# A change to a kernel

A Trainium2 kernel in raw Bass. Each change is traced through the code before it is run; then its result is given, and at the end why.

## The inputs

From the reference program:

~~~python
kernel_name = 'mk_vit_tower_cls_d2_tok_img768_r4_f3ec01'
~~~

The reference program's inputs, by name, type and shape:

~~~text
x: float32 [16, 3, 96, 96]
cls_tok: float32 [1, 1, 192]
L0_tok_W_proj: float32 [192, 768]
L0_tok_b_proj: float32 [192]
L0_attn_w_qkv: float32 [576, 192]
L0_attn_b_qkv: float32 [576]
L0_attn_w_proj: float32 [192, 192]
L0_attn_b_proj: float32 [192]
L0_ffn_gate_w: float32 [192, 4]
L0_ffn_gate_b: float32 [4]
L0_ffn_gate_center: float32 [4]
L0_ffn_w1: float32 [4, 192, 768]
L0_ffn_b1: float32 [4, 768]
L0_ffn_w2: float32 [4, 768, 192]
L0_ffn_b2: float32 [4, 192]
L1_attn_w_qkv: float32 [192, 576]
L1_attn_w_proj: float32 [192, 192]
L1_attn_b_proj: float32 [192]
L1_ffn_scale: float32 [192]
L1_ffn_gate_w: float32 [16, 192]
L1_ffn_gate_b: float32 [16]
L1_ffn_w1: float32 [16, 192, 384]
L1_ffn_b1: float32 [16, 384]
L1_ffn_w2: float32 [16, 192, 192]
L1_ffn_b2: float32 [16, 192]
~~~

## The kernel

This version passes the check below. Parts that the changes do not touch are left out, as marked.

~~~python
from contextlib import ExitStack
import concourse.bass as bass
from concourse import mybir
F32 = mybir.dt.float32
F32R = mybir.dt.float32r
ALU = mybir.AluOpType
ACT = mybir.ActivationFunctionType
AX_X = mybir.AxisListType.X
P = 128
IMAGES = 16
PATCH = 16
SIDE = 6
CHANNELS = 3
EMBED = 192
REST = EMBED - P
SEQ = SIDE * SIDE + 1
TOKENS = IMAGES * SEQ
HALF = TOKENS // 2
HALF_IMAGES = IMAGES // 2
TILES = (TOKENS + P - 1) // P
LAST = TOKENS - (TILES - 1) * P
PATCH_CHUNKS = CHANNELS * PATCH * PATCH // P
HEADS = 12
HEAD = EMBED // HEADS
HEADS_A = P // HEAD
# ... lines 26 to 33 left out
CHUNKS0 = HIDDEN0 // P
EXPERTS1 = 16
TOP = 4
PAIRS = EXPERTS1 // 2
UNITS = 3
# ... lines 39 to 46 left out
LATE = dict(b1=EXPERTS0 * CHUNKS0, pair_b1=PAIRS * 2 * UNITS, gate_b=EXPERTS0, center=EXPERTS0,
# ... lines 48 to 51 left out
    at, out = 0, {}
# ... lines 53 to 56 left out
EARLY_AT, EARLY_N = places(EARLY)
LATE_AT, LATE_N = places(LATE)
# ... lines 59 to 69 left out
def vit_tower(nc, x, w_embed, start, early, late, mult, att0, att1, ffn0, ffn1, out):
    ctx = ExitStack()
    with ctx:
# ... lines 73 to 94 left out
        def sem(name):
            return ctx.enter_context(nc.semaphore(name))
        h = keep("h", [P, TILES, EMBED])
        n = keep("n", [P, TILES, EMBED])
        x_hi = keep("x_hi", [P, TOKENS], F32R)
        x_lo = keep("x_lo", [P, TOKENS], F32R)
        x_rest = keep("x_rest", [P, TOKENS], F32R)
        ce = keep("ce", [P, EARLY_N])
        cl = keep("cl", [P, LATE_N])
# ... lines 104 to 106 left out
        stats = keep("stats", [P, TILES, 6])
        moments = keep("moments", [P, TILES, 2])
        spread = keep("spread", [P, TILES])
        spread2 = keep("spread2", [P, TILES])
        factor = keep("factor", [P, TILES])
        shift = keep("shift", [P, TILES])
        score_rows = keep("score_rows", [EXPERTS1, TOKENS])
        rstd = keep("rstd", [P, TILES])
# ... lines 115 to 129 left out
        lin_b1 = keep("lin_b1", [P, PAIRS * 2 * UNITS])
# ... lines 131 to 138 left out
        w_raw, px_raw = placed(r_raw, ("w_raw", [P, PATCH_CHUNKS, EMBED], F32),
                               ("px_raw", [P, PATCH_CHUNKS, TOKENS], F32))
        w_split, px_hi, px_lo = placed(r_split, ("w_split", [P, 2, PATCH_CHUNKS, EMBED], F32R),
                                       ("px_hi", [P, PATCH_CHUNKS, TOKENS], F32R),
                                       ("px_lo", [P, PATCH_CHUNKS, TOKENS], F32R))
        (start_rows,) = placed(r_work, ("start_rows", [P, TILES, EMBED], F32))
        (a0_raw,) = placed(r_att_raw, ("a0_raw", [P, ATT0_N], F32))
        (a1_raw,) = placed(r_att_raw, ("a1_raw", [P, ATT1_N], F32))
        (y,) = placed(r_att_raw, ("y", [P, TILES, EMBED], F32))
        (a0,) = placed(r_att_w, ("a0", [P, 2, ATT0_N], F32R))
# ... lines 149 to 151 left out
        (f0,) = placed(r_split, ("f0", [P, 2, 2, FFN0_N], F32R))
# ... lines 153 to 165 left out
        glu, act1, lin, prod, hid1, hid1_hi, hid1_lo = placed(
            r_work, ("glu", [P, 2, TOKENS], F32), ("act1", [P, 2, TOKENS], F32),
            ("lin", [P, 2, TOKENS], F32), ("prod", [P, TOKENS], F32), ("hid1", [P, 2, TOKENS], F32),
# ... lines 169 to 171 left out
        ps = ctx.enter_context(nc.psum_tensor("ps", [P, 8, 512], F32))
        def cut(tensor, at, name):
            return tensor[:, at[name][0]:at[name][1]]
        ident = cut(ce, EARLY_AT, "ident")
        def rows_of(t):
            return P if t < TILES - 1 else LAST
        def halves(ap):
            return ap.rearrange("p (a c) -> p a c", a=2)
        def token_out(t):
            return ps[0:rows_of(t), t // 2, (t % 2) * EMBED:(t % 2 + 1) * EMBED]
# ... lines 182 to 189 stand in the diff
        early_in, late_in, mult_in, att0_in, att1_in = (
            sem(s) for s in ("early_in", "late_in", "mult_in", "att0_in", "att1_in"))
        px_in = [sem(f"px_in{c}") for c in range(PATCH_CHUNKS)]
        f0_in = [sem(f"f0_in{i}") for i in range(2)]
        f1_in = [sem(f"f1_in{i}") for i in range(2)]
        start_in, out_done = sem("start_in"), sem("out_done")
        px_hi_ready, px_lo_ready, embed_done = sem("px_hi_ready"), sem("px_lo_ready"), sem("embed_done")
        blank_ready, h_blank = sem("blank_ready"), sem("h_blank")
        mult_hi_ready, mult_lo_ready = sem("mult_hi_ready"), sem("mult_lo_ready")
        att_hi_ready, att_lo_ready, att1_hi_ready = sem("att_hi_ready"), sem("att_lo_ready"), sem("att1_hi_ready")
        ones_ready = sem("ones_ready")
# ... lines 201 to 206 stand in the diff
        A = []
        for layer in range(2):
            A.append({s: sem(f"{s}{layer}") for s in (
                "qk_done", "qk_read", "x3_act", "x3_dve", "k_ready", "q_ready", "keys_act", "keys_pool",
                "v_done", "v_ready", "s_done", "max_ready", "s_read", "p_ready", "pt_done", "pt_ready",
                "o_done", "div_ready", "o_ready", "ot_done", "ot_hi", "ot_lo", "proj_done")})
        last_added = sem("last_added")
        rows_done, rows_ready = sem("rows_done"), sem("rows_ready")
        gate0_done, s0_raw, s0_ready, top0_ready, pick0_ready, left0_ready, chosen_ready = (
            sem(s) for s in ("gate0_done", "s0_raw", "s0_ready", "top0_ready", "pick0_ready", "left0_ready", "chosen_ready"))
        f0_hi_ready, f0_lo_ready, up0_done, hid0_ready, hid0_hi_ready, hid0_lo_ready, down0_done, y0_added, b2_added = (
            sem(s) for s in ("f0_hi_ready", "f0_lo_ready", "up0_done", "hid0_ready", "hid0_hi_ready",
                             "hid0_lo_ready", "down0_done", "y0_added", "b2_added"))
        gate1_done, s1_ready, top1_ready, pick1_ready, left1_ready, among_ready, gap_ready, exp_ready, weigh_ready, gsum_ready, grec_ready, gate_ready = (
            sem(s) for s in ("gate1_done", "s1_ready", "top1_ready", "pick1_ready", "left1_ready", "among_ready",
                             "gap_ready", "exp_ready", "weigh_ready", "gsum_ready", "grec_ready", "gate_ready"))
        gt_done, gt_hi, gt_lo, lin_b1_ready = sem("gt_done"), sem("gt_hi"), sem("gt_lo"), sem("lin_b1_ready")
        up1_hi, up1_lo, down1_hi, down1_lo = sem("up1_hi"), sem("up1_lo"), sem("down1_hi"), sem("down1_lo")
        glu_done, lin_done, bc_done, bc_ready, glu_ready, lin_read, lin_ready, act1_ready, prod_ready, hid1_ready, hid1_hi_ready, hid1_lo_ready, down1_done = (
            sem(s) for s in ("glu_done", "lin_done", "bc_done", "bc_ready", "glu_ready", "lin_read", "lin_ready", "act1_ready",
                             "prod_ready", "hid1_ready", "hid1_hi_ready", "hid1_lo_ready", "down1_done"))
        result_ready = sem("result_ready")
        block = ctx.enter_context(nc.Block())
        @block.sync
        def _(sp):
            for c in range(PATCH_CHUNKS):
                if c < 2:
# ... lines 234 to 242 stand in the diff
                if e == 0:
                    sp.wait_ge(px_lo_ready, PATCH_CHUNKS + 2)
                if e >= 2:
                    sp.wait_ge(f0_lo_ready, e - 1)
                sp.dma_start(f0_raw[:, e % 2, :], ffn0[e]).then_inc(f0_in[e % 2], 16)
                if e == 1:
                    sp.wait_ge(att_lo_ready, 1)
                    sp.dma_start(a1_raw[:], att1).then_inc(att1_in, 16)
            sp.wait_ge(f0_lo_ready, EXPERTS0)
            for q in range(2):
                sp.dma_start(f1_raw[:, q, :], ffn1[q]).then_inc(f1_in[q], 16)
            with sp.Fori(1, PAIRS // 2) as i:
                for q in range(2):
                    sp.wait_ge(down1_lo, i * 2 + (q - 1))
                    sp.dma_start(f1_raw[:, q, :], ffn1[bass.ds(i * 2 + q, 1)].rearrange("a p c -> (a p) c")
                                 ).then_inc(f1_in[q], 16)
            for k in range(2):
                sp.wait_ge(result_ready, k + 1)
                sp.dma_start(out[k * 2 * P:(k + 1) * 2 * P, :].rearrange("(t p) c -> p t c", p=P), n[:, 2 * k:2 * k + 2, :]
                             ).then_inc(out_done, 16)
            sp.wait_ge(result_ready, 3)
            sp.dma_start(out[4 * P:TOKENS, :], n[0:LAST, 4, :]).then_inc(out_done, 16)
            sp.wait_ge(out_done, 48)
        @block.gpsimd
        def _(pool):
            def power(stage):
                for k, (lo, hi) in enumerate(PARTS):
                    if stage == 3:
                        pool.wait_ge(spread2_ready, k + 1)
                        pool.tensor_tensor(factor[:, lo:hi], spread2[:, lo:hi], minus_half[:, lo:hi], ALU.pow).then_inc(factor_ready, 1)
                    pool.wait_ge(spread_ready, len(PARTS) * stage + k + 1)
                    pool.tensor_tensor(rstd[:, lo:hi], spread[:, lo:hi], minus_half[:, lo:hi], ALU.pow).then_inc(rstd_ready, 1)
            def bias_rows(stage, bias):
                pool.wait_ge(n_ready, TILES * (stage + 1))
                pool.tensor_tensor(h[:], h[:], bias.unsqueeze(1).broadcast_to([P, TILES, EMBED]),
                                   ALU.add).then_inc(h_biased, 1)
            def keys_rest(layer):
                s = A[layer]
                pool.wait_ge(s["k_ready"], 2)
                for b in range(0, IMAGES, HALF_IMAGES):
                    kk = k_b[:, b * SEQ:(b + HALF_IMAGES) * SEQ].rearrange("p (b k) -> p b k", k=SEQ)
                    pool.tensor_tensor(
                        kb_b[:, b:b + HALF_IMAGES, :, :],
                        kk.unsqueeze(2).broadcast_to([REST, HALF_IMAGES, HEADS_B, SEQ]),
                        cut(ce, EARLY_AT, "head")[0:REST, 0:HEADS_B].unsqueeze(1).unsqueeze(3)
                        .broadcast_to([REST, HALF_IMAGES, HEADS_B, SEQ]),
                        ALU.mult).then_inc(s["keys_pool"], 1)
            def split(raw, hi, lo, hi_sem, hi_count, lo_sem):
                pool.tensor_tensor(hi, raw, one[:, 0:1].broadcast_to(list(raw.shape)), ALU.mult).then_inc(hi_sem, 1)
                pool.wait_ge(hi_sem, hi_count)
                pool.tensor_tensor(lo, raw, hi.bitcast(F32), ALU.subtract).then_inc(lo_sem, 1)
            pool.memset(minus_half[:], -0.5).then_inc(blank_ready, 1)
            pool.memset(one[:], 1.0).then_inc(blank_ready, 1)
            for t in (qz_a, qz_b):
                pool.memset(t[:], 0.0).then_inc(blank_ready, 1)
            for t in (s0, s1, pick0, pick1):
                pool.memset(t[:], EMPTY).then_inc(blank_ready, 1)
            pool.memset(gate_t[:].bitcast(F32), 0.0).then_inc(blank_ready, 1)
            pool.wait_ge(early_in, 16)
            trio = cut(ce, EARLY_AT, "trio")[0:STACK].rearrange("p (j d) -> p j d", d=HEAD)[:, :, 0:1]
            pool.tensor_copy(vb[:, :, :, TRIO * HEAD:].rearrange("p b g j -> p (b g) j"),
# ... lines 304 to 311 stand in the diff
            pool.wait_ge(mult_hi_ready, 1)
            pool.tensor_tensor(cm_lo[:], cm_raw[:, 0:MULT_SPLIT], cm_hi[:, 0:MULT_SPLIT].bitcast(F32),
                               ALU.subtract).then_inc(mult_lo_ready, 1)
            for e in range(EXPERTS0):
                pool.wait_ge(f0_in[e % 2], 16 * (e // 2 + 1))
                if e == 0:
                    pool.wait_ge(embed_done, 3)
                if e == 1:
                    pool.wait_ge(A[0]["v_done"], HALF_IMAGES)
                if e >= 2:
                    pool.wait_ge(down0_done, CHUNKS0 * (e - 1))
                split(f0_raw[:, e % 2, :], f0[:, e % 2, 0, :], f0[:, e % 2, 1, :], f0_hi_ready, e + 1, f0_lo_ready)
# ... lines 324 to 327 left out
            split(a1_raw[:], a1[:, 0, :], a1[:, 1, :], att1_hi_ready, 1, att_lo_ready)
            power(2)
            bias_rows(2, cut(cl, LATE_AT, "bproj1"))
            keys_rest(1)
            pool.wait_ge(down0_done, EXPERTS0 * CHUNKS0)
            def split_pair(q, i):
                first = isinstance(i, int)
                pool.wait_ge(f1_in[q], 16 if first else i * 16 + 16)
                if not first:
                    pool.wait_ge(lin_done, i * (2 * UNITS) + UNITS * (q - 1))
                split(f1_raw[:, q, 0:UP1_N], up1[:, q, 0, :], up1[:, q, 1, :], up1_hi,
                      q + 1 if first else i * 2 + (q + 1), up1_lo)
                if not first:
                    pool.wait_ge(down1_done, i * (2 * UNITS) + UNITS * (q - 1))
                split(f1_raw[:, q, UP1_N:], down1[:, q, 0, :], down1[:, q, 1, :], down1_hi,
                      q + 1 if first else i * 2 + (q + 1), down1_lo)
# ... lines 344 to 353 left out
        def _(pe):
            def mm(o, lhs, rhs, start, stop):
                return pe.matmul(o, lhs, rhs, start=start, stop=stop, skip_group_check=True)
            def turn_rows(stage):
                if stage == 0:
# ... lines 359 to 371 stand in the diff
                        pe.wait_ge(ready, 2 + t)
                    passes = features(t * P, rows_of(t))
                    for k, (stat, c, part) in enumerate(passes):
                        at = chunk_at[c]
                        last = mm(token_out(t), stat, w[:, part, at:at + EMBED], k == 0, k == len(passes) - 1)
                    if t % 2 or t == TILES - 1:
                        last.then_inc(signal, 1)
            def attention(layer, w, chunk, units):
                s = A[layer]
                stage = 2 * layer
                pe.wait_ge(att_lo_ready, layer + 1)
                def queries_keys(u):
# ... lines 384 to 392 stand in the diff
                def image_values(i):
                    if i >= 2:
                        pe.wait_ge(s["v_ready"], i - 1)
                    for j in range(2):
# ... lines 397 to 409 left out
                def scores(g):
# ... lines 411 to 419 left out
                    if layer:
                        far, same = cut(cm_hi, MULT_AT, "far"), cut(cm_hi, MULT_AT, "same")
                        mm(ps[0:m, bank, 0:HEADS * SEQ], same[0:SEQ, 0:m], far[0:SEQ, :], True, False)
                    for j, b in enumerate(group):
# ... lines 424 to 426 left out
                        done = mm(ps[0:m, bank, HEADS_A * SEQ:HEADS * SEQ], qz_b[:, b, 0:m],
                                  kb_b[:, b, :, :].rearrange("p h k -> p (h k)"), False, last)
                    done.then_inc(s["s_done"], 1)
# ... lines 430 to 475 left out
                        values(g - 2)
                turn_outputs(2)
                turn_outputs(3)
                rows_product(w, (2 * chunk, 2 * chunk + EMBED), s["ot_lo"], s["proj_done"])
# ... lines 480 to 487 stand in the diff
            def turn_scores(layer, experts, signal):
                pe.wait_ge(rows_ready, 2 * (layer + 1))
                for t in range(TILES):
                    m = rows_of(t)
# ... lines 492 to 512 stand in the diff
            turn_rows(1)
            gates(1, "gate", EXPERTS0)
            def up0(u):
                e, c = divmod(u, CHUNKS0)
# ... lines 517 to 520 left out
                for hf in range(2):
                    for k, (mov, ch, part) in enumerate(features(hf * HALF, HALF)):
                        at = ch * HIDDEN0 + c * P
                        last = mm(ps[:, 3 + 2 * (u % 2) + hf, 0:HALF], f0[:, e % 2, part, at:at + P], mov, k == 0, k == 4)
                last.then_inc(up0_done, 1)
# ... lines 526 to 536 stand in the diff
                if u < units0:
                    up0(u)
                if u == 0:
                    turn_scores(0, EXPERTS0, gate0_done)
                if u >= 2:
# ... lines 542 to 556 left out
            def broadcast_gate(q, expert, hf, pair):
# ... lines 558 to 562 left out
                mm(ps[:, 7, 0:HALF], pick, gate_t[0:GATE_ROWS, hf * HALF:(hf + 1) * HALF], True, True).then_inc(bc_done, 1)
            def up1_unit(q, col, bank, signal):
                for hf in range(2):
                    for k, (mov, ch, part) in enumerate(features(hf * HALF, HALF)):
                        at = ch * 2 * UNITS * P + col * P
                        last = mm(ps[:, bank + hf, 0:HALF], up1[:, q, part, at:at + P], mov, k == 0, k == 4)
                last.then_inc(signal, 1)
            def down1_unit(slot, count, stop):
# ... lines 571 to 573 left out
                down(hid1_hi[:, slot, :], hid1_lo[:, slot, :], down1[:, q, 0, at:at + EMBED],
                     down1[:, q, 1, at:at + EMBED], False, stop,
                     signal=sums_done if stop else None).then_inc(down1_done, 1)
            def two_pairs(i):
                first = isinstance(i, int)
                for slot in range(2 * UNITS):
# ... lines 580 to 584 left out
                    if not (first and slot == 0):
                        pe.wait_ge(glu_ready, unit)
                    up1_unit(q, u, 3, glu_done)
                    if first and slot == 0:
                        turn_scores(1, EXPERTS1, gate1_done)
                    elif first and slot == 1:
                        pass
                    elif first and slot == 2:
                        pe.wait_ge(gt_lo, 2)
                        broadcast_gate(q, 0, 0, pair)
                    elif not (first and slot == 0) and u < 2:
                        broadcast_gate(q, u, 0, pair)
                    if not (first and slot == 0):
                        pe.wait_ge(lin_read, unit)
# ... lines 599 to 609 left out
                    if not (first and slot < UNITS):
# ... lines 611 to 620 left out
        def _(act):
            def copy(o, i):
                return act.activation(o, i, ACT.Copy)
            def load_table(function):
                act.activation(table_sink[:], one[:], function)
            def feature_hi(stage):
                for k, (bank, lo, hi) in enumerate(TURNED):
                    act.wait_ge(turned, 4 * stage + k + 1)
                    m, dst = (REST, x_rest) if k % 2 else (P, x_hi)
                    copy(dst[0:m, lo:hi], ps[0:m, bank, 0:hi - lo]).then_inc(x_hi_ready, 1)
            def attention(layer):
                s = A[layer]
                act.wait_ge(x_lo_ready, 8 * layer + 4)
                for dst, src in ((x3_hi, x_hi), (x3_rest, x_rest)):
# ... lines 635 to 637 left out
                for hd in range(HEADS_A):
                    act.activation(kb_a[:, :, hd, :], k_a[:].rearrange("p (b k) -> p b k", k=SEQ), ACT.Copy,
                                   scale=ce[:, EARLY_AT["head"][0] + hd:EARLY_AT["head"][0] + hd + 1]).then_inc(s["keys_act"], 1)
                def soften(g):
                    m = SEQ * len(GROUPS[g])
                    act.wait_ge(s["s_read"], g + 1)
                    act.activation(probs[0:m, g % 2], probs[0:m, g % 2], ACT.Exp, scale=SCALE).then_inc(s["p_ready"], 1)
# ... lines 645 to 657 left out
                for k in range(4):
# ... lines 659 to 661 left out
                    dst = (x_rest if rest else x_hi)[0:m, hf * HALF:(hf + 1) * HALF]
                    src = ps[0:m, 3 + 2 * rest + hf, 0:HALF]
                    if layer:
                        copy(dst, src).then_inc(s["ot_hi"], 1)
                    else:
                        at = EARLY_AT["bv"][0] + rest
                        act.activation(dst, src, ACT.Identity, bias=ce[0:m, at:at + 1]).then_inc(s["ot_hi"], 1)
            def keep_rows(layer, experts):
# ... lines 670 to 687 stand in the diff
            load_table(ACT.Gelu)
            keep_rows(0, EXPERTS0)
            act.wait_ge(late_in, 16)
            for u in range(EXPERTS0 * CHUNKS0):
                act.wait_ge(up0_done, u + 1)
                if u >= 2:
                    act.wait_ge(hid0_lo_ready, u - 1)
                act.activation(halves(hid0[:, u % 2, :]), ps[:, 3 + 2 * (u % 2):5 + 2 * (u % 2), 0:HALF], ACT.Gelu,
# ... lines 696 to 706 stand in the diff
            def turned_gates():
                act.wait_ge(blank_ready, 9)
                act.wait_ge(gt_done, 1)
                copy(gate_t[0:EXPERTS1, 0:4 * P], ps[0:EXPERTS1, 0, 0:4 * P]).then_inc(gt_hi, 1)
                copy(gate_t[0:EXPERTS1, 4 * P:], ps[0:EXPERTS1, 1, 0:LAST]).then_inc(gt_hi, 1)
            def two_pairs(i):
                first = isinstance(i, int)
                for slot in range(2 * UNITS):
# ... lines 715 to 717 left out
                    def keep_gate(expert, hf):
                        act.wait_ge(bc_done, pair * 4 + (2 * expert + hf + 1))
                        cols, mix = slice(hf * HALF, (hf + 1) * HALF), slice(expert * REST, (expert + 1) * REST)
                        if hf == 0 and not (first and q == 0):
                            act.wait_ge(hid1_ready, pair * UNITS - (2 - expert))
                        copy(gate_bc[:, expert, cols], ps[:, 7, 0:HALF])
                        copy(gate_bc[mix, 2 + q, cols], ps[mix, 7, 0:HALF]).then_inc(bc_ready, 1)
                    def swish():
                        act.wait_ge(glu_ready, unit + 1)
                        if not (first and slot < 2):
                            act.wait_ge(prod_ready, unit - 1)
                        act.activation(act1[:, slot % 2, :], glu[:, slot % 2, :], ACT.Gelu_apprx_sigmoid).then_inc(act1_ready, 1)
                    def linear():
                        act.wait_ge(lin_done, unit + 1)
                        if not (first and slot < 2):
                            act.wait_ge(prod_ready, unit - 1)
                        at = UNITS + q * 2 * UNITS + u
                        column = lin_b1[:, at:at + 1] if first else lin_b1[:, bass.ds(i * (4 * UNITS) + at, 1)]
# ... lines 736 to 752 stand in the diff
                    else:
                        if u < 2:
                            keep_gate(u, 0)
                        swish()
                        linear()
                        if u < 2:
                            keep_gate(u, 1)
                        hidden_hi((slot - 1) % (2 * UNITS), unit, first)
            def hidden_hi(slot, count, free):
                act.wait_ge(hid1_ready, count)
# ... lines 763 to 769 stand in the diff
            hidden_hi(2 * UNITS - 1, UNITS * PAIRS, False)
        @block.vector
        def _(dve):
            sub, add, mult = ALU.subtract, ALU.add, ALU.mult
            def tt(o, a, b, op):
# ... lines 775 to 819 stand in the diff
            def bank_rows(tensor, k):
                if k == 2:
                    return tensor[0:LAST, TILES - 1, :]
                return tensor[:, 2 * k:2 * k + 2, :].rearrange("p t c -> p (t c)")
            def bank_sums(k):
                return last_out if k == 2 else ps[:, k, 0:2 * EMBED]
            def feature_lo(stage):
                for k, (bank, lo, hi) in enumerate(TURNED):
                    dve.wait_ge(x_hi_ready, 4 * stage + k + 1)
                    m = REST if k % 2 else P
                    hi_part = (x_rest if k % 2 else x_hi)[0:m, lo:hi]
                    dst = x_rest[REST:P, lo:hi] if k % 2 else x_lo[:, lo:hi]
                    tt(dst, ps[0:m, bank, 0:hi - lo], hi_part.bitcast(F32), sub).then_inc(x_lo_ready, 1)
# ... lines 833 to 839 left out
            def attention(layer):
                s = A[layer]
                dve.wait_ge(x_lo_ready, 8 * layer + 4)
                dve.tensor_copy(x3_lo[:].rearrange("p b (r k) -> p b r k", r=TRIO), thrice(x_lo[:])).then_inc(s["x3_dve"], 1)
                def keep_values():
                    trio = cut(ce, EARLY_AT, "trio")[0:STACK]
                    for i in range(HALF_IMAGES):
                        dve.wait_ge(s["v_done"], i + 1)
                        tt(vb[:, 2 * i:2 * i + 2, :, 0:TRIO * HEAD].rearrange("p b g c -> p (b g) c"),
                           ps[0:STACK, 7 * (1 - i % 2), 0:2 * EMBED].rearrange("p (g c) -> p g c", c=TRIO * HEAD),
                           trio.unsqueeze(1).broadcast_to([STACK, 2 * TRIOS, TRIO * HEAD]), mult).then_inc(s["v_ready"], 1)
                if layer == 0:
                    cos = cut(ce, EARLY_AT, "cos").unsqueeze(1).broadcast_to([P, 2, HALF])
                    sin = cut(ce, EARLY_AT, "sin").unsqueeze(1).broadcast_to([P, 2, HALF])
                    def rotate(p):
# ... lines 855 to 858 left out
                        for k, (dst, table) in enumerate(((turn1, cos), (turn2, sin))):
                            u = 2 * p + k
                            dve.wait_ge(s["qk_done"], u + 1)
                            dve.scalar_tensor_tensor(
                                out=halves(dst[:]), in0=ps[:, 3 + 2 * k:5 + 2 * k, 0:HALF],
                                scalar=ce[:, EARLY_AT["bqk"][0] + u:EARLY_AT["bqk"][0] + u + 1], in1=table,
                                op0=add, op1=mult).then_inc(s["qk_read"], 1)
                        dve.wait_ge(s["qk_read"], 2 * p + 2)
                    dve.wait_ge(blank_ready, 9)
                    rotate(0)
                    tt(k_a[:], turn1[:], turn2[:], add).then_inc(s["k_ready"], 1)
                    rotate(1)
                    tt(k_b[:], turn1[REST:P, :], turn2[REST:P, :], add).then_inc(s["k_ready"], 1)
                    for hf in range(2):
                        for b, g, e in ((hf * 8, 2, 3), (hf * 8 + 6, 1, 2)):
                            tt(diagonal(qz_b, b, g, e), place(turn1[0:REST, :], b, g, e), place(turn2[0:REST, :], b, g, e), add
                               ).then_inc(s["q_ready"], 1)
                    rotate(2)
                    for hf in range(2):
                        for b, g, e in ((hf * 8, 2, 3), (hf * 8 + 6, 1, 2)):
                            tt(diagonal(qz_a, b, g, e), place(turn1[:], b, g, e), place(turn2[:], b, g, e), add
                               ).then_inc(s["q_ready"], 1)
                else:
                    dve.wait_ge(s["qk_done"], 1)
                    dve.tensor_copy(halves(k_a[:]), ps[:, 3:5, 0:HALF]).then_inc(s["k_ready"], 1)
                    dve.wait_ge(s["qk_done"], 2)
                    dve.tensor_copy(halves(k_b[:]), ps[REST:P, 5:7, 0:HALF]).then_inc(s["k_ready"], 1)
# ... lines 886 to 895 left out
                def center(g):
# ... lines 897 to 903 left out
                    tt(probs[0:m, g % 2], sc, o_max[0:m, g % 2, :].unsqueeze(2).broadcast_to([m, HEADS, SEQ]), sub
                       ).then_inc(s["s_read"], 1)
                def divide(g):
# ... lines 907 to 916 left out
                    for k, (j, cnt) in enumerate(parts):
                        o = ps[0:SEQ, OUT_BANKS[g % 2][k], 0:cnt * TRIOS * VCOLS].rearrange("p (r c) -> p r c", c=VCOLS)
                        b = group[0] + j
                        ins = tt(o_sb[:, b:b + cnt, :].rearrange("p b (r t d) -> p (b r) t d", t=TRIO, d=HEAD),
                                 o[:, :, 0:TRIO * HEAD].rearrange("p r (t d) -> p r t d", d=HEAD),
                                 o_div[:, j:j + cnt].rearrange("p b r t -> p (b r) t").unsqueeze(3)
                                 .broadcast_to([SEQ, cnt * TRIOS, TRIO, HEAD]), mult)
# ... lines 924 to 929 left out
                for k in range(4):
# ... lines 931 to 933 left out
                    cols = slice(hf * HALF, (hf + 1) * HALF)
                    src = ps[0:m, 3 + 2 * rest + hf, 0:HALF]
                    hi_part = (x_rest if rest else x_hi)[0:m, cols].bitcast(F32)
                    dst = x_rest[REST:P, cols] if rest else x_lo[:, cols]
                    if layer:
                        tt(dst, src, hi_part, sub).then_inc(s["ot_lo"], 1)
                    else:
                        at = EARLY_AT["bv"][0] + rest
                        dve.scalar_tensor_tensor(out=dst, in0=src, scalar=ce[0:m, at:at + 1], in1=hi_part, op0=add, op1=sub
                                                 ).then_inc(s["ot_lo"], 1)
            def add_output(layer):
                def add_bank(k):
# ... lines 946 to 948 left out
                    tt(bank_rows(h, k), bank_sums(k), bank_rows(h, k), add).then_inc(h_ready, 1)
                return add_bank
            dve.memset(h[:, TILES - 1, :], 0.0).then_inc(h_blank, 1)
            for c in range(PATCH_CHUNKS):
                if c < 2:
                    dve.wait_ge(px_hi_ready, 2 * c + 1)
# ... lines 955 to 961 stand in the diff
                dve.wait_ge(embed_done, k + 1)
                tt(bank_rows(h, k), bank_sums(k), bank_rows(start_rows, k), add).then_inc(h_ready, 1)
            norm(0, add_start)
            feature_lo(0)
# ... lines 966 to 968 left out
            def shifted(raw, experts, dst, bias, sem_):
                for lo, hi, m in ((0, 4, P), (4, 5, LAST)):
                    tt(dst[0:m, lo:hi, 0:experts], raw[0:m, lo * experts:hi * experts].rearrange("p (t e) -> p t e", e=experts),
                       bias[0:m].unsqueeze(1).broadcast_to([m, hi - lo, experts]), add).then_inc(sem_, 1)
# ... lines 973 to 982 left out
            def choose():
                dve.wait_ge(gate0_done, 1)
                dve.wait_ge(late_in, 16)
                shifted(ps[:, 7, :], EXPERTS0, s0, cut(cl, LATE_AT, "gate_b"), s0_raw)
                dve.wait_ge(s0_raw, 2)
                tt(s0[:, :, 0:EXPERTS0], s0[:, :, 0:EXPERTS0],
                   cut(cl, LATE_AT, "center").unsqueeze(1).broadcast_to([P, TILES, EXPERTS0]), sub).then_inc(s0_ready, 1)
                first_ones(s0, pick0, s0_left, 1, s0_ready, 1, top0_ready, pick0_ready, left0_ready)
                tt(chosen[:], s0_left[:, :, 0:EXPERTS0], s0[:, :, 0:EXPERTS0], ALU.not_equal).then_inc(chosen_ready, 1)
            def split_hidden0(u):
# ... lines 993 to 997 left out
                tt(hid0_lo[:, u % 4, :], hid0[:, u % 2, :], hid0_hi[:, u % 4, :].bitcast(F32), sub).then_inc(hid0_lo_ready, 1)
            b2 = cut(cl, LATE_AT, "b2").rearrange("p (e c) -> p e c", c=EMBED)
            def add_bias(e):
                dve.wait_ge(chosen_ready, 1)
                dve.wait_ge(h_biased, 1)
                for t in range(TILES):
                    m = rows_of(t)
                    if e:
                        dve.wait_ge(y0_added, TILES * (e - 1) + t + 1)
                    dve.scalar_tensor_tensor(out=h[0:m, t, :], in0=b2[0:m, e, :], scalar=chosen[0:m, t, e:e + 1],
                                             in1=h[0:m, t, :], op0=mult, op1=add).then_inc(b2_added, 1)
            def add_expert(e, t, signal):
                m = rows_of(t)
                dve.wait_ge(b2_added, TILES * e + t + 1)
                dve.scalar_tensor_tensor(out=h[0:m, t, :], in0=token_out(t), scalar=chosen[0:m, t, e:e + 1],
                                         in1=h[0:m, t, :], op0=mult, op1=add).then_inc(signal, 1)
            for u in range(EXPERTS0 * CHUNKS0):
                e, c = divmod(u, CHUNKS0)
# ... lines 1016 to 1018 left out
                if c == 1 and e:
                    dve.wait_ge(down0_done, CHUNKS0 * e)
# ... lines 1021 to 1024 left out
            def add_last_expert(k):
# ... lines 1026 to 1029 left out
                else:
                    dve.wait_ge(down0_done, EXPERTS0 * CHUNKS0)
# ... lines 1032 to 1038 left out
            dve.tensor_scalar(lin_b1[:], b1, 1.0, None, add).then_inc(lin_b1_ready, 1)
            def find_gates():
# ... lines 1041 to 1043 left out
                tt(among[:], s1_left[:, :, 0:EXPERTS1], s1[:, :, 0:EXPERTS1], ALU.not_equal).then_inc(among_ready, 1)
                tt(gate[:], s1[:, :, 0:EXPERTS1], top8[:, :, 0:1].broadcast_to([P, TILES, EXPERTS1]), sub).then_inc(gap_ready, 1)
                dve.wait_ge(exp_ready, 1)
                dve.wait_ge(among_ready, 1)
                tt(gate[:], gate[:], among[:], mult).then_inc(weigh_ready, 1)
# ... lines 1049 to 1053 left out
                tt(gate[:], gate[:], gate_sum[:].unsqueeze(2).broadcast_to([P, TILES, EXPERTS1]), mult).then_inc(gate_ready, 1)
# ... lines 1055 to 1061 left out
            def hidden(slot, count):
                dve.wait_ge(lin_read, count)
# ... lines 1064 to 1067 left out
                tt(prod[:], part, act1[:, slot % 2, :], mult).then_inc(prod_ready, 1)
                dve.wait_ge(prod_ready, count)
            def weigh(slot, pair):
                q, u = divmod(slot, UNITS)
                dve.wait_ge(bc_ready, pair * 4 + (2 if u == 0 else 4))
                tt(hid1[:, slot % 2, :], prod[:], gate_bc[:, (0, 1, 2 + q)[u], :], mult).then_inc(hid1_ready, 1)
            def hidden_lo(slot, count):
                dve.wait_ge(hid1_hi_ready, count)
                tt(hid1_lo[:, slot, :], hid1[:, slot % 2, :], hid1_hi[:, slot, :].bitcast(F32), sub).then_inc(hid1_lo_ready, 1)
            def two_pairs(i):
                first = isinstance(i, int)
# ... lines 1079 to 1111 left out
            for k in range(3):
# ... lines 1113 to 1116 left out
                tt(bank_rows(n, k), bank_sums(k), bank_rows(h, k), add).then_inc(result_ready, 1)
# ... lines 1118 to 1120 left out
PARTS = [(0, 2), (2, 4), (4, TILES)]
GATE_ROWS = 32 + EXPERTS1
def kernel(x, cls_tok, L0_tok_W_proj, L0_tok_b_proj, L0_attn_w_qkv, L0_attn_b_qkv, L0_attn_w_proj,
# ... lines 1124 to 1133 left out
    def rows(v):
        return np.broadcast_to(v.reshape(1, -1), (P, v.size))
# ... lines 1136 to 1163 left out
    att0 = np.concatenate([chunked(w_qkv.T[:, cols0]).reshape(P, -1),
# ... lines 1165 to 1177 left out
        for lo in (0, EMBED):
# ... lines 1179 to 1182 left out
    for q in range(PAIRS):
# ... lines 1184 to 1186 left out
        down = np.concatenate([w2_1[a][:P], w2_1[b][:P], np.concatenate([w2_1[a][P:], w2_1[b][P:]])], axis=1)
# ... lines 1188 to 1200 left out
    mult = np.concatenate([chunked(arr["L0_ffn_gate_w"]).reshape(P, -1), chunked(arr["L1_ffn_gate_w"].T).reshape(P, -1),
# ... lines 1202 to 1210 left out
~~~

## The check

Each version is built for the chip and then run in the instruction-level simulator with its race detector on. The run must end, and the outputs must be finite and agree with the reference within bounds. A version can fail by a data race, a semaphore race, a deadlock, NaN or inf, wrong values, a read of memory that it has not written, or a refusal by the build. The simulator fills memory that was never written with NaN and refuses most reads of bytes that still belong to an earlier tile.

## Change 1, to the kernel above

~~~diff
--- before.py
+++ after.py
@@ -182,8 +182,8 @@
         last_out = ps[0:LAST, 2, 0:EMBED]
         def features(lo, size):
             s = slice(lo, lo + size)
-            return [(x_hi[:, s], 0, 0), (x_hi[:, s], 0, 1), (x_rest[:, s], 1, 0),
-                    (x_rest[:, s], 1, 1), (x_lo[:, s], 0, 0)]
+            return [(x_hi[:, s], 0, 0), (x_hi[:, s], 0, 1), (x_lo[:, s], 0, 0),
+                    (x_rest[:, s], 1, 0), (x_rest[:, s], 1, 1)]
         def thrice(ap):
             return ap.rearrange("p (b k) -> p b k", k=SEQ).unsqueeze(2).broadcast_to([P, IMAGES, TRIO, SEQ])
         wraw_in = [sem(f"wraw_in{c}") for c in range(2)]
@@ -201,6 +201,7 @@
         h_ready, h_biased = sem("h_ready"), sem("h_biased")
         stats_ready, moments_ready, spread_ready, rstd_ready, n_ready = (
             sem(s) for s in ("stats_ready", "moments_ready", "spread_ready", "rstd_ready", "n_ready"))
+        n_scaled = sem("n_scaled")
         y_ready, z_ready, shift_ready = sem("y_ready"), sem("z_ready"), sem("shift_ready")
         spread2_ready, factor_ready, sums_done = sem("spread2_ready"), sem("factor_ready"), sem("sums_done")
         turned, x_hi_ready, x_lo_ready = sem("turned"), sem("x_hi_ready"), sem("x_lo_ready")
@@ -234,9 +235,9 @@
                     cols = W_PARTS[c]
                     sp.dma_start(w_raw[:, cols, :], w_embed[:, cols, :]).then_inc(wraw_in[c], 16)
                 sp.dma_start(px_raw[:, c, :], x[c]).then_inc(px_in[c], 16)
+            sp.dma_start(a0_raw[:], att0).then_inc(att0_in, 16)
+            sp.dma_start(start_rows[:], start).then_inc(start_in, 16)
             sp.dma_start(ce[:], early).then_inc(early_in, 16)
-            sp.dma_start(start_rows[:], start).then_inc(start_in, 16)
-            sp.dma_start(a0_raw[:], att0).then_inc(att0_in, 16)
             sp.dma_start(cm_raw[:], mult).then_inc(mult_in, 16)
             sp.dma_start(cl[:], late).then_inc(late_in, 16)
             for e in range(EXPERTS0):
@@ -304,8 +305,6 @@
                              trio.rearrange("p j d -> p d j").broadcast_to([STACK, IMAGES * TRIOS, TRIO])
                              ).then_inc(ones_ready, 1)
             pool.wait_ge(blank_ready, 9)
-            pool.wait_ge(att_hi_ready, 1)
-            pool.tensor_tensor(a0[:, 1, :], a0_raw[:], a0[:, 0, :].bitcast(F32), ALU.subtract).then_inc(att_lo_ready, 1)
             power(0)
             bias_rows(0, cut(ce, EARLY_AT, "bproj"))
             keys_rest(0)
@@ -359,13 +358,25 @@
                     pe.wait_ge(early_in, 16)
                 for lo, hi, bank in ((0, 3, 3), (3, TILES, 4)):
                     for t in range(lo, hi):
-                        pe.wait_ge(n_ready, TILES * stage + t + 1)
+                        if stage == 3 and t < 2:
+                            pe.wait_ge(n_scaled, t + 1)
+                        elif stage == 3:
+                            pe.wait_ge(n_ready, TILES * stage + t - 1)
+                        else:
+                            pe.wait_ge(n_ready, TILES * stage + t + 1)
                         m, at = rows_of(t), (t - lo) * P
                         first = pe.transpose(ps[:, bank, at:at + m], n[0:m, t, 0:P], ident[0:m, 0:m])
                         if t == hi - 1:
                             first.then_inc(turned, 1)
                         rest = pe.transpose(ps[0:REST, bank + 2, at:at + m], n[0:m, t, P:EMBED], ident[0:m, 0:m])
                     rest.then_inc(turned, 1)
+            def features_ready(stage, hf, k):
+                if k == 0:
+                    pe.wait_ge(x_hi_ready, 4 * stage + 1 + 2 * hf)
+                if k == 2:
+                    pe.wait_ge(x_lo_ready, 4 * stage + 1 + 2 * hf)
+                if k == 3:
+                    pe.wait_ge(x_lo_ready, 4 * stage + 2 + 2 * hf)
             def rows_product(w, chunk_at, ready, signal):
                 for t in range(TILES):
                     if t in (0, 2):
@@ -384,9 +395,9 @@
                     if u >= 2:
                         pe.wait_ge(s["k_ready"] if layer else s["qk_read"], u - 1)
                     for hf in range(2):
-                        if u == 0:
-                            pe.wait_ge(x_lo_ready, 4 * stage + 2 + 2 * hf)
                         for k, (mov, c, part) in enumerate(features(hf * HALF, HALF)):
+                            if u == 0:
+                                features_ready(stage, hf, k)
                             at = c * chunk + u * P
                             last = mm(ps[:, 3 + 2 * (u % 2) + hf, 0:HALF], w[:, part, at:at + P], mov, k == 0, k == 4)
                     last.then_inc(s["qk_done"], 1)
@@ -480,8 +491,8 @@
             def gates(stage, name, experts):
                 pe.wait_ge(mult_lo_ready, 1)
                 for hf in range(2):
-                    pe.wait_ge(x_lo_ready, 4 * stage + 2 + 2 * hf)
                     for k, (mov, c, part) in enumerate(features(hf * HALF, HALF)):
+                        features_ready(stage, hf, k)
                         at = MULT_AT[name][0] + c * experts
                         last = mm(ps[0:experts, hf, 0:HALF], (cm_hi, cm_lo)[part][:, at:at + experts], mov, k == 0, k == 4)
                     last.then_inc(rows_done, 1)
@@ -492,21 +503,33 @@
                     last = pe.transpose(ps[0:m, 7, t * experts:(t + 1) * experts], score_rows[0:experts, t * P:t * P + m],
                                         ident[0:experts, 0:experts])
                 last.then_inc(signal, 1)
-            def down(hi, lo, w_hi, w_lo, first, stop, before=None, signal=None):
+            def free_bank(e):
+                def before(t, k):
+                    if t % 2 == 0 and k == 0:
+                        pe.wait_ge(y0_added, TILES * (e - 1) + min(t + 2, TILES))
+                return before
+            def down(hi, lo, w_hi, w_lo, first, stop, before=None, signal=None, tile_by_tile=False):
                 passes = list(enumerate(((hi, w_hi), (hi, w_lo), (lo, w_hi))))
-                order = [(t, p) for t in range(TILES) for p in passes] if signal or before else [(t, p) for p in passes for t in range(TILES)]
+                order = [(t, p) for t in range(TILES) for p in passes] if signal or tile_by_tile else [(t, p) for p in passes for t in range(TILES)]
                 for t, (k, (stat, w)) in order:
-                    if before and k == 0 and t % 2 == 0:
-                        before(t)
+                    if before:
+                        before(t, k)
                     last = mm(token_out(t), stat[:, t * P:t * P + rows_of(t)], w,
                               first and k == 0 and t % 2 == 0, stop and k == 2)
                     if signal and k == 2 and t % 2:
                         last.then_inc(signal, 1)
                 return last
             for c in range(PATCH_CHUNKS):
-                pe.wait_ge(px_lo_ready, c + min(c, 1) + 2)
+                done = c + min(c, 1)
+                def chunk_ready(t, k):
+                    if t == 0 and k == 0:
+                        pe.wait_ge(px_hi_ready, done + 2)
+                    if t == 0 and k == 1:
+                        pe.wait_ge(px_lo_ready, min(done + 1, 3))
+                    if t == 0 and k == 2:
+                        pe.wait_ge(px_lo_ready, done + 2)
                 last = down(px_hi[:, c, :], px_lo[:, c, :], w_split[:, 0, c, :], w_split[:, 1, c, :], c == 0, c == PATCH_CHUNKS - 1,
-                            signal=embed_done if c == PATCH_CHUNKS - 1 else None)
+                            before=chunk_ready, signal=embed_done if c == PATCH_CHUNKS - 1 else None)
             last.then_inc(embed_done, 1)
             turn_rows(0)
             attention(0, a0, ATT0_CHUNK, len(QK0))
@@ -526,11 +549,9 @@
             def down0(u):
                 e, c = divmod(u, CHUNKS0)
                 pe.wait_ge(hid0_lo_ready, u + 1)
-                def free(t):
-                    pe.wait_ge(y0_added, TILES * (e - 1) + min(t + 2, TILES))
                 at = 2 * HIDDEN0 + c * EMBED
                 down(hid0_hi[:, u % 4, :], hid0_lo[:, u % 4, :], f0[:, e % 2, 0, at:at + EMBED],
-                     f0[:, e % 2, 1, at:at + EMBED], c == 0, c == CHUNKS0 - 1, before=free if c == 0 and e else None,
+                     f0[:, e % 2, 1, at:at + EMBED], c == 0, c == CHUNKS0 - 1, before=free_bank(e) if c == 0 and e else None, tile_by_tile=c == 0 and e,
                      signal=sums_done if u == units0 - 1 else None).then_inc(down0_done, 1)
             units0 = EXPERTS0 * CHUNKS0
             for u in range(units0 + 2):
@@ -670,18 +691,18 @@
                 for hf in range(2):
                     act.wait_ge(rows_done, 2 * layer + hf + 1)
                     copy(score_rows[0:experts, hf * HALF:(hf + 1) * HALF], ps[0:experts, hf, 0:HALF]).then_inc(rows_ready, 1)
-            act.wait_ge(blank_ready, 9)
             for c in range(PATCH_CHUNKS):
                 if c < 2:
                     act.wait_ge(wraw_in[c], 16)
                     copy(w_split[:, 0, W_PARTS[c]], w_raw[:, W_PARTS[c]]).then_inc(px_hi_ready, 1)
                 act.wait_ge(px_in[c], 16)
                 copy(px_hi[:, c, :], px_raw[:, c, :]).then_inc(px_hi_ready, 1)
-            act.wait_ge(early_in, 16)
             act.wait_ge(att0_in, 16)
             copy(a0[:, 0, :], a0_raw[:]).then_inc(att_hi_ready, 1)
             act.wait_ge(mult_in, 16)
             copy(cm_hi[:], cm_raw[:]).then_inc(mult_hi_ready, 1)
+            act.wait_ge(blank_ready, 9)
+            act.wait_ge(early_in, 16)
             feature_hi(0)
             attention(0)
             feature_hi(1)
@@ -696,11 +717,18 @@
                                bias=cl[:, LATE_AT["b1"][0] + u:LATE_AT["b1"][0] + u + 1]).then_inc(hid0_ready, 1)
             feature_hi(2)
             attention(1)
+            act.wait_ge(factor_ready, 1)
+            for t in range(2):
+                act.wait_ge(z_ready, t + 1)
+                act.activation(n[:, t, :], n[:, t, :], ACT.Copy, scale=factor[:, t:t + 1]).then_inc(n_scaled, 1)
             feature_hi(3)
             keep_rows(1, EXPERTS1)
             act.wait_ge(shift_ready, 1)
             for t in range(TILES):
                 act.activation(y[:, t, :], h[:, t, :], ACT.Identity, bias=shift[:, t:t + 1], scale=rstd[:, t:t + 1]).then_inc(y_ready, 1)
+            act.wait_ge(lin_b1_ready, 1)
+            act.wait_ge(lin_done, 1)
+            act.activation(halves(lin[:, 0, :]), ps[:, 5:7, 0:HALF], ACT.Identity, bias=lin_b1[:, UNITS:UNITS + 1]).then_inc(lin_read, 1)
             act.wait_ge(gap_ready, 1)
             act.activation(gate[:], gate[:], ACT.Exp).then_inc(exp_ready, 1)
             load_table(ACT.Gelu_apprx_sigmoid)
@@ -736,17 +764,16 @@
                         act.activation(halves(lin[:, slot % 2, :]), ps[:, 5:7, 0:HALF], ACT.Identity, bias=column).then_inc(lin_read, 1)
                     if first and slot == 0:
                         swish()
+                    elif first and slot == 1:
+                        turned_gates()
                         linear()
-                    elif first and slot == 1:
-                        linear()
-                        turned_gates()
                         swish()
                     elif first and slot == 2:
                         keep_gate(0, 0)
+                        keep_gate(0, 1)
+                        linear()
+                        keep_gate(1, 0)
                         swish()
-                        linear()
-                        keep_gate(0, 1)
-                        keep_gate(1, 0)
                         keep_gate(1, 1)
                         hidden_hi(0, 1, True)
                         hidden_hi(1, 2, True)
@@ -763,7 +790,6 @@
                 if not free:
                     act.wait_ge(down1_done, count - 2 * UNITS)
                 copy(hid1_hi[:, slot, :], hid1[:, slot % 2, :]).then_inc(hid1_hi_ready, 1)
-            act.wait_ge(lin_b1_ready, 1)
             two_pairs(0)
             with act.Fori(1, PAIRS // 2) as i:
                 two_pairs(i)
@@ -775,45 +801,60 @@
                 return dve.tensor_tensor(o, a, b, op)
             def norm(stage, add_bank):
                 mean, var = moments[:, :, 0], moments[:, :, 1]
-                def statistics(k):
+                def tile_stats(t):
+                    dve.wait_ge(h_ready, 3 * stage + t // 2 + 1)
+                    dve.bn_stats(stats[:, t, :], h[:, t, :]).then_inc(stats_ready, 1)
+                def tile_moments(t):
+                    dve.wait_ge(stats_ready, TILES * stage + t + 1)
+                    dve.bn_aggr(moments[:, t, :], stats[:, t, :]).then_inc(moments_ready, 1)
+                def part_spread(k):
                     lo, hi = PARTS[k]
-                    for t in range(lo, hi):
-                        dve.wait_ge(h_ready, 3 * stage + k + 1)
-                        dve.bn_stats(stats[:, t, :], h[:, t, :]).then_inc(stats_ready, 1)
-                    for t in range(lo, hi):
-                        dve.wait_ge(stats_ready, TILES * stage + t + 1)
-                        dve.bn_aggr(moments[:, t, :], stats[:, t, :]).then_inc(moments_ready, 1)
                     dve.wait_ge(moments_ready, TILES * stage + hi)
                     if stage == 3:
                         dve.tensor_scalar(spread2[:, lo:hi], var[:, lo:hi], 1.0 + EPS, EPS * EPS, mult, add).then_inc(spread2_ready, 1)
                     dve.tensor_scalar(spread[:, lo:hi], var[:, lo:hi], EPS, None, add).then_inc(spread_ready, 1)
+                def scaled(t):
                     if stage == 3:
                         dve.wait_ge(late_in, 16)
-                        for t in range(lo, hi):
-                            dve.scalar_tensor_tensor(out=n[:, t, :], in0=h[:, t, :], scalar=moments[:, t, 0:1],
-                                                     in1=cut(cl, LATE_AT, "scale"), op0=sub, op1=mult).then_inc(z_ready, 1)
-                def rows(k):
-                    lo, hi = PARTS[k]
+                        dve.scalar_tensor_tensor(out=n[:, t, :], in0=h[:, t, :], scalar=moments[:, t, 0:1],
+                                                 in1=cut(cl, LATE_AT, "scale"), op0=sub, op1=mult).then_inc(z_ready, 1)
+                def row(t):
+                    k = t // 2
                     if stage == 3:
+                        if t < 2:
+                            return
                         dve.wait_ge(factor_ready, k + 1)
+                        dve.wait_ge(z_ready, t + 1)
+                        dve.tensor_scalar(n[:, t, :], n[:, t, :], factor[:, t:t + 1], None, mult).then_inc(n_ready, 1)
                     else:
                         dve.wait_ge(rstd_ready, len(PARTS) * stage + k + 1)
-                    for t in range(lo, hi):
-                        if stage == 3:
-                            dve.wait_ge(z_ready, t + 1)
-                            row = dve.tensor_scalar(n[:, t, :], n[:, t, :], factor[:, t:t + 1], None, mult)
-                        else:
-                            row = dve.tensor_scalar(n[:, t, :], h[:, t, :], moments[:, t, 0:1], rstd[:, t:t + 1], sub, mult)
-                        row.then_inc(n_ready, 1)
+                        dve.tensor_scalar(n[:, t, :], h[:, t, :], moments[:, t, 0:1], rstd[:, t:t + 1], sub, mult).then_inc(n_ready, 1)
                 add_bank(0)
-                statistics(0)
+                tile_stats(0)
+                tile_stats(1)
                 add_bank(1)
-                statistics(1)
-                rows(0)
+                tile_moments(0)
+                tile_moments(1)
+                tile_stats(2)
+                tile_stats(3)
+                part_spread(0)
+                scaled(0)
+                scaled(1)
+                tile_moments(2)
+                tile_moments(3)
                 add_bank(2)
-                statistics(2)
-                rows(1)
-                rows(2)
+                part_spread(1)
+                scaled(2)
+                tile_stats(4)
+                row(0)
+                row(1)
+                tile_moments(4)
+                row(2)
+                part_spread(2)
+                scaled(3)
+                scaled(4)
+                row(3)
+                row(4)
                 if stage == 3:
                     dve.wait_ge(rstd_ready, len(PARTS) * (stage + 1))
                     dve.scalar_tensor_tensor(out=shift[:], in0=mean, scalar=-1.0, in1=rstd[:], op0=mult, op1=mult).then_inc(shift_ready, 1)
@@ -955,7 +996,8 @@
                     tt(w_split[:, 1, W_PARTS[c]], w_raw[:, W_PARTS[c]], w_split[:, 0, W_PARTS[c]].bitcast(F32), sub).then_inc(px_lo_ready, 1)
                 dve.wait_ge(px_hi_ready, c + min(c, 1) + 2)
                 tt(px_lo[:, c, :], px_raw[:, c, :], px_hi[:, c, :].bitcast(F32), sub).then_inc(px_lo_ready, 1)
-            dve.wait_ge(early_in, 16)
+            dve.wait_ge(att_hi_ready, 1)
+            tt(a0[:, 1, :], a0_raw[:], a0[:, 0, :].bitcast(F32), sub).then_inc(att_lo_ready, 1)
             dve.wait_ge(start_in, 16)
             dve.wait_ge(h_blank, 1)
             def add_start(k):
~~~

### Trace

1. Hunks, in order.
- `features`: x_lo pass moves from fifth to third.
- New semaphore `n_scaled`.
- Sync queue: order of the `a0_raw`, `start_rows` and `ce` loads.
- Pool: the a0 low split and its `att_hi_ready` wait are removed.
- PE `turn_rows`: stage 3 waits; new `features_ready(stage, hf, k)` on `x_hi_ready`/`x_lo_ready`.
- `queries_keys` (banks 3 to 6) and `gates` (banks 0, 1): the whole-half wait is replaced by per-pass waits.
- `down`: `before(t, k)`, `tile_by_tile`; embedding waits split into `chunk_ready`.
- `down0`: `free_bank(e)`.
- ACT: `blank_ready`/`early_in` waits moved later; two rows of `n` scaled; first `lin` taken before the Exp; slots 1 and 2 reordered; `lin_b1_ready` wait moved.
- DVE `norm`: work per tile, new order; a0 low split added, `early_in` wait removed.

2. The new pass order. `features` now gives hi/part 0, hi/part 1, lo/part 0, rest/part 0, rest/part 1. Users pass `k == 0` as start and `k == 4` as stop, and every tuple carries its own chunk and part. The sum is the same five products. Nothing is lost here.

3. The counts in `features_ready`. ACT's `feature_hi` raises `x_hi_ready` four times per stage: x_hi of the first columns, x_rest of the first, x_hi of the rest, x_rest of the rest. DVE's `feature_lo` raises `x_lo_ready` in the same order. Stage 0, hf 0: k=0 waits `x_hi_ready` 1, k=2 waits `x_lo_ready` 1, k=3 waits `x_lo_ready` 2. The first group is three tiles, 384 columns, and HALF is 296, so operand data is present. hf 1 waits 3, 3, 4. The x_rest high rows are covered too, since DVE's second step waits for `x_hi_ready` 2. As operand guards these hold. What of the output banks?

4. The output bank of u=0 in `queries_keys`. `mm(ps[:, 3 + 2 * (u % 2) + hf, 0:HALF], ...)` with u=0, hf=0 writes bank 3, partitions 0 to 127, columns 0 to 295. What sits in bank 3 at that time? `turn_rows` has `for lo, hi, bank in ((0, 3, 3), (3, TILES, 4))` and puts `pe.transpose(ps[:, bank, at:at + m], n[0:m, t, 0:P], ...)` for tiles 0, 1, 2 there. Its readers are two:
- ACT: `copy(dst[0:m, lo:hi], ps[0:m, bank, 0:hi - lo]).then_inc(x_hi_ready, 1)`;
- DVE: `dve.wait_ge(x_hi_ready, 4 * stage + k + 1)` and then `tt(dst, ps[0:m, bank, 0:hi - lo], hi_part.bitcast(F32), sub).then_inc(x_lo_ready, 1)`.
TURNED itself is left out, but the 128-row transposes of the first group exist only in bank 3, and step k=0 of both loops needs them.

5. The first trip. ACT finishes its bank 3 copy; `x_hi_ready` becomes 1. That one event releases DVE's subtraction reading bank 3 and also PE's k=0 matmul writing bank 3 with start. PE's next related wait is at k=2, `x_lo_ready` 1, after two matmuls have written the bank. Does anything else hold PE back? `attention` waits `att_lo_ready` layer+1. For layer 0 that is now DVE's a0 subtraction, placed before `norm(0)` and `feature_lo(0)`, so it says nothing of the later read. For layer 1 it is raised by Pool's `split(a1_raw...)`, also unrelated. `queries_keys` is printed in full at u=0 up to the first matmul: only `if u >= 2` precedes. The removed line `pe.wait_ge(x_lo_ready, 4 * stage + 2 + 2 * hf)` was what followed DVE's read.

6. The second half. hf=1, k=0 waits `x_hi_ready` 3 and writes bank 4. DVE's read of bank 4 is its third step, which also starts at `x_hi_ready` 3 and is reported only at `x_lo_ready` 3. PE has seen only 2, from hf 0's k=3. The same gap appears again. Bank 5 and u=1 are safe, because `x_lo_ready` 4 was waited for at hf 1, k=3. The Trainium skill's page on PSUM says a TensorE write and a VectorE access on one bank and quadrant must be kept apart by semaphores, and that a collision gives an error and wrong read data.

7. `gates`: outputs go to banks 0 and 1, not to 3 or 4. Their earlier readers, the h additions, precede the norm whose rows were transposed. `up0(0)` writes banks 3 and 4 only after `gates` has reached `x_lo_ready` 4·stage+4. No overlap there.

8. Embedding counts. `px_hi_ready` runs w0=1, px0=2, w1=3, px1=4, px2=5. With done 0, 2, 3, the k=0 waits are 2, 4, 5. Low parts: k=1 waits 1, 3, 3; k=2 waits 2, 4, 5. These match the DVE order. `chunk_ready` is called within its own loop trip, so `done` is current. `free_bank(e)` keeps tile order through `tile_by_tile`.

9. The a0 split on DVE waits `att_hi_ready` 1, from ACT's copy after `att0_in`; both lie after the pixel work on each engine, so no cycle is formed. Dropping DVE's `early_in` wait is covered: x_lo data depends on transposes that PE issued after `early_in`.

10. Norm order. Each part's spread waits `moments_ready` for its hi; increments stay in tile order 0 to 4. `tile_stats(4)` follows `add_bank(2)`. For stage 3, rows 2, 3, 4 raise `n_ready` to 16, 17, 18, and PE waits 15+t−1 = 16, 17, 18. Tiles 0 and 1 wait `n_scaled` 1 and 2, and ACT reads `n` after `z_ready` 1 and 2. `factor_ready` 1 covers columns 0 and 1. Consistent.

11. ACT's early `lin` needs `lin_done` 1 and `lin_b1_ready`, the latter raised by DVE before `find_gates`. PE's slot 0 needs `turn_scores(1)`, fed by `keep_rows(1)` earlier on ACT. No cycle shows in the printed lines; the slot 1 and 2 lines of PE and DVE are partly left out and cannot be followed.

12. Weighing. The fault met first is in layer 0's attention: PE's k=0 matmul into bank 3 against DVE's subtraction out of bank 3, both released by `x_hi_ready` 1, with no edge between them. It is there on every schedule and recurs in bank 4 and in layer 1. Wrong x_lo values could follow, but the race detector should report the unordered pair first. The forecast is a data race on PSUM.

Verdict before the run: it fails with a data race (chance of passing: 4 in 100).

### Result

The version failed with a data race.

~~~text
PsumBankConflict: PSUM bank conflict (core 0): PE WRITE(ps) and the earlier DVE READ(ps) both use PSUM bank 3, partitions 0-31, and nothing orders them: the earlier instruction is DVE instruction #32 and engine PE is only synchronized with DVE instructions through #31.
Prior Instruction I-3053 : DVE TensorTensor wait:S[x_hi_ready]>=1 out=[dt.float32r@x_lo_52_set:[[592, 128], [1, 384]]] in=[dt.float32@ps_set+1536:[[4096, 128], [1, 384]], dt.float32@x_hi_51_set:[[592, 128], [1, 384]]] op=AluOpType.subtract  update:S[x_lo_ready]++1
Current Instruction I-452 :  PE Matmult wait:S[x_hi_ready]>=1 out=[dt.float32@ps_set+1536:[[4096, 128], [1, 296]]] in=[dt.float32r@x_hi_51_set:[[592, 128], [1, 296]], dt.float32r@a0_95_set:[[4608, 128], [1, 128]]] start_tensor_calc=True stop_tensor_calc=False tile_size=(128, 128) tile_position=(0, 0) 
~~~

## Trying a fix

Steps 4 and 5 found it: DVE #32 is `feature_lo`'s bank 3 subtraction, I-452 the u=0, k=0 matmul; both wait `x_hi_ready` 1. Step 6 gives bank 4's twin. `queries_keys` must wait per half for the bank's reader; `gates` (step 7) needs nothing.

~~~diff
--- before.py
+++ after.py
@@ -396,4 +396,6 @@
                         pe.wait_ge(s["k_ready"] if layer else s["qk_read"], u - 1)
                     for hf in range(2):
+                        if u == 0:
+                            pe.wait_ge(x_lo_ready, 4 * stage + 1 + 2 * hf)
                         for k, (mov, c, part) in enumerate(features(hf * HALF, HALF)):
                             if u == 0:
~~~

PE now waits `x_lo_ready` 1 before bank 3 and 3 before bank 4, plus 4 per stage; in layer 1 that is 9 and 11. DVE raises each after its read of that bank, and needs only ACT copies and finished transposes, so no cycle arises. The x_rest waits stay at k=3, and `gates` keeps its per-pass waits. The remaining risk is a second fault behind the first, chiefly in the reordered ACT slots 1 and 2, whose partner lines are partly left out. Chance of passing: 88 in 100.

The patched version passed the check.

The pass confirms that waits on `x_lo_ready` 1 and 3 order PE behind DVE's reads of banks 3 and 4, in layer 1 as well; the patched version was not run on a chip. The patch cures the fault and adds no order beyond what the banks need. It gives up the overlap of unit 0's first two passes with those reads, and makes the waits at `k == 0` and `k == 2` redundant in `queries_keys`, since DVE raises `x_lo_ready` to each of these counts only after its own wait for the same count of `x_hi_ready`. `gates` keeps that overlap.

## Why change 1 failed

The deciding rule is on the Trainium skill's PSUM page: TensorE and VectorE may not use one bank and quadrant at once. Before the change, `pe.wait_ge(x_lo_ready, 4 * stage + 2 + 2 * hf)` stood ahead of each half's first matmul and covered DVE's read. On a chip an overlap raises `PSUM_COLLISION` and can corrupt the read; the matmul can also overwrite columns before DVE has read them (not run).

The trace in hindsight. The forecast was right, by the right cause. Steps 4 and 5 decided it, and step 6 found the same gap in bank 4; these steps hold.

Step 7 holds too. The last wait in `gates` is at hf 1, k=3: 4·stage+2+2 = 4·stage+4, and it follows DVE's bank 3 and 4 reads, counts 1 and 3 of the stage.

The pass of the patched version also settles, for the simulator, the slot 1 and 2 order that step 11 left open because it rested partly on left-out lines.

To carry over. When a coarse wait before an accumulation group is split into per-pass operand waits, check also which engine may still read or write the PSUM bank that the group's first matmul writes.
